# A change to a kernel

A Trainium2 kernel in Tile for eight cores. Each change is traced through the code before it is run; then its result is given, and at the end why.

## The inputs

From the reference program:

~~~python
kernel_name = 'mk_adj_resnorm_d1_adj_r2_d3861d'
~~~

The reference program's inputs, by name, type and shape, before any split over the cores:

~~~text
x: bfloat16 [32, 256, 128]
adj: bfloat16 [32, 256, 256]
L0_gnn_w_se: bfloat16 [3, 128]
L0_gnn_b_se: bfloat16 [3]
L0_gnn_conv1_w: bfloat16 [128, 128, 1]
L0_gnn_bn1_g: bfloat16 [128]
L0_gnn_bn1_b: bfloat16 [128]
L0_gnn_bn1_m: bfloat16 [128]
L0_gnn_bn1_v: bfloat16 [128]
L0_gnn_conv2_w: bfloat16 [128, 128, 17]
L0_gnn_bn2_g: bfloat16 [128]
L0_gnn_bn2_b: bfloat16 [128]
L0_gnn_bn2_m: bfloat16 [128]
L0_gnn_bn2_v: bfloat16 [128]
L0_gnn_w_msg: bfloat16 [128, 128]
L0_gnn_b_msg: bfloat16 [128]
L0_gnn_w_ih: bfloat16 [384, 256]
L0_gnn_b_ih: bfloat16 [384]
L0_gnn_w_hh: bfloat16 [384, 128]
L0_gnn_b_hh: bfloat16 [384]
~~~

## The kernel

This version passes the check below.

~~~python
import concourse.bass as bass
import concourse.tile as tile
from concourse import mybir
from concourse.libnrt import PhysicalAddress, get_dma_mask_from_physical, logical_to_physical_core_id
from concourse.masks import make_identity
ACT = mybir.ActivationFunctionType
ALU = mybir.AluOpType
AX = mybir.AxisListType
BF = mybir.dt.bfloat16
F32 = mybir.dt.float32
I32 = mybir.dt.int32
NB, N, D, TAPS = 4, 256, 128, 17
T = NB * N
EPS = 1e-5
def input_shard_spec():
    eight = ("core_a", "core_b", "hbm")
    return {"x": (eight, None, None), "adj": (eight, None, None)}
def kernel(tc, ins, outs):
    nc = tc.nc
    I = {k.replace("L0_gnn_", ""): v for k, v in ins.items()}
    out = outs[0]
    ET = mybir.EngineType
    with (
        tc.sbuf_pool(name="sb", bufs=1) as P,
        tc.tile_pool(name="ps", bufs=1, space=bass.MemoryType.PSUM) as PS,
        nc.allow_non_contiguous_dma("bias columns"),
    ):
        y = P.tile([128, NB, 2, D], BF, name="y")
        gather = [P.tile([128, 8, 2 * D], BF, name=f"gather{b}") for b in range(NB)]
        with tc.manual_schedule(engines={ET.PE, ET.Activation, ET.DVE, ET.Pool, ET.SP}):
            compute(tc, nc, I, P, PS, y, gather, out)
def compute(tc, nc, I, P, PS, y, gather, out):
    V = nc.vector
    col = lambda a: a.rearrange("(g p) -> p g", p=128)
    cb = P.tile([128, 16], BF, name="cb")
    xT = P.tile([128, T], BF, name="xT")
    nc.sync.dma_start_transpose(xT[:], I["x"].rearrange("b n d -> (b n) d"))
    wse3 = P.tile([128, 3], BF, name="wse3")
    nc.scalar.dma_start(out=wse3[:], in_=I["w_se"].rearrange("c d -> d c"))
    w2 = P.tile([128, D, TAPS], BF, name="w2")
    nc.scalar.dma_start(out=w2[:, 0:64, :], in_=I["conv2_w"][:, 0:64, :])
    nc.scalar.dma_start(out=cb[:, 6:7], in_=col(I["bn1_b"]))
    nc.scalar.dma_start(out=w2[:, 64:128, :], in_=I["conv2_w"][:, 64:128, :])
    ri = P.tile([128, 1], I32, name="ri")
    nc.gpsimd.iota(ri[:], [[0, 1]], base=0, channel_multiplier=1)
    nc.gpsimd.dma_start(out=cb[:, 0:1], in_=col(I["bn1_v"]))
    nc.gpsimd.dma_start(out=cb[:, 2:3], in_=col(I["bn1_g"]))
    nc.gpsimd.dma_start(out=cb[:, 4:5], in_=col(I["bn1_m"]))
    ident = P.tile([128, 128], BF, name="ident")
    make_identity(nc, ident[:])
    nc.gpsimd.dma_start(out=cb[:, 1:2], in_=col(I["bn2_v"]))
    w1T = P.tile([128, D], BF, name="w1T")
    nc.sync.dma_start_transpose(w1T[:], I["conv1_w"].rearrange("o i k -> o (i k)"))
    nc.sync.dma_start(out=cb[:, 5:6], in_=col(I["bn2_m"]))
    nc.sync.dma_start(out=cb[:, 7:8], in_=col(I["bn2_b"]))
    nc.sync.dma_start(out=cb[:, 3:4], in_=col(I["bn2_g"]))
    bmsg = P.tile([128, D], BF, name="bmsg")
    nc.sync.dma_start(out=bmsg[:], in_=I["b_msg"].rearrange("(r d) -> r d", r=1).broadcast_to([128, D]))
    wmT = P.tile([128, D], BF, name="wmT")
    nc.sync.dma_start_transpose(wmT[:], I["w_msg"][:, :])
    adjT = P.tile([128, 2, NB * N], BF, name="adjT")
    nc.sync.dma_start_transpose(adjT[:], I["adj"].rearrange("b n m -> (b n) m"))
    wa = P.tile([1, 1], F32, name="wa")
    nc.scalar.activation(wa[:], ident[0:1, 0:1], ACT.Exp)
    whT = P.tile([128, 3 * D], BF, name="whT")
    nc.sync.dma_start_transpose(whT[:], I["w_hh"][:, :])
    wiT = P.tile([128, 2, 3 * D], BF, name="wiT")
    nc.sync.dma_start_transpose(wiT[:], I["w_ih"][:, :])
    nc.sync.dma_start(out=cb[:, 8:11], in_=col(I["b_ih"]))
    nc.sync.dma_start(out=cb[:, 11:14], in_=col(I["b_hh"]))
    warm = P.tile([128, 512], BF, name="warm")
    V.memset(warm[:], -1.0)
    ones = P.tile([128, 128], BF, name="ones")
    nc.gpsimd.memset(ones[:], 1.0)
    mhalf = P.tile([128, 2], F32, name="mhalf")
    nc.gpsimd.memset(mhalf[:], -0.5)
    leps = P.tile([128, 1], F32, name="leps")
    nc.gpsimd.memset(leps[:], (EPS / D) ** 0.5)
    eps = P.tile([128, 1], F32, name="eps")
    nc.gpsimd.memset(eps[:], EPS)
    wp = PS.tile([128, 512], F32, name="wp", tag="c", bufs=2)
    def spin(n, cols=512):
        for _ in range(n):
            nc.tensor.matmul(wp[:, 0:cols], warm[:, 0:128], warm[:, 0:cols], start=True, stop=True)
    spin(6)
    rm = P.tile([128, 1], I32, name="rm")
    V.tensor_single_scalar(rm[:], ri[:], 31, op=ALU.bitwise_and)
    rf = P.tile([128, 1], F32, name="rf")
    V.tensor_copy(rf[:], rm[:])
    K = P.tile([128, 16], F32, name="K")
    kc = lambda i: K[:, i : i + 1]
    isS, g2, g5, g8, g11, neg, loN, cN, t1, cM, oneM, isS2 = [kc(i) for i in range(12)]
    V.tensor_single_scalar(isS, rf[:], 2.5, op=ALU.is_lt)
    V.tensor_single_scalar(g2, rf[:], 2.5, op=ALU.is_gt)
    V.tensor_single_scalar(g5, rf[:], 5.5, op=ALU.is_gt)
    V.tensor_single_scalar(g8, rf[:], 8.5, op=ALU.is_gt)
    V.tensor_single_scalar(g11, rf[:], 11.5, op=ALU.is_gt)
    V.tensor_scalar(neg, isS, 1.0, None, op0=ALU.subtract)
    V.tensor_sub(loN, g5, g8)
    V.tensor_sub(oneM, g2, g8)
    V.tensor_scalar(isS2, isS, 2.0, None, op0=ALU.mult)
    V.scalar_tensor_tensor(t1, g5, -1.0, loN, op0=ALU.mult, op1=ALU.subtract)
    V.tensor_scalar(cN, t1, 1.0, None, op0=ALU.add)
    V.scalar_tensor_tensor(t1, g11, -2.0, g8, op0=ALU.mult, op1=ALU.add)
    V.tensor_add(cM, t1, isS2)
    b1 = P.tile([128, 1], F32, name="b1")
    wS = P.tile([128, 11, 3], BF, name="wS")
    V.tensor_copy(wS[:], wse3[:].unsqueeze(1).broadcast_to([128, 11, 3]))
    wSf = wS[:].rearrange("p a c -> p (a c)")
    sp = PS.tile([128, N], F32, name="sp", tag="g", bufs=4)
    for b in range(NB):
        nc.tensor.matmul(sp[32 * b : 32 * b + 32, :], wSf[:, 0:32], xT[:, b * N : (b + 1) * N], start=True, stop=True)
    ve = P.tile([128, 2], F32, name="ve")
    rs = P.tile([128, 2], F32, name="rs")
    sc = P.tile([128, 2], F32, name="sc")
    bb = P.tile([128, 2], F32, name="bb")
    def bn_scale(i):
        k = slice(i, i + 1)
        nc.gpsimd.tensor_scalar(ve[:, k], cb[:, k], EPS, None, op0=ALU.add)
        nc.gpsimd.tensor_tensor(rs[:, k], ve[:, k], mhalf[:, k], op=ALU.pow)
        nc.gpsimd.tensor_mul(sc[:, k], cb[:, 2 + i : 3 + i], rs[:, k])
    bn_scale(0)
    nc.gpsimd.tensor_mul(b1[:], cb[:, 4:5], sc[:, 0:1])
    nc.gpsimd.tensor_sub(b1[:], cb[:, 6:7], b1[:])
    cen = P.tile([128, 128], BF, name="cen")
    V.tensor_scalar(cen[:], ident[:], -1.0 / D, None, op0=ALU.add)
    cen2 = P.tile([128, 128], BF, name="cen2")
    V.tensor_scalar(cen2[:], cen[:], 2.0, None, op0=ALU.mult)
    cenm = P.tile([128, 128], BF, name="cenm")
    V.tensor_scalar(cenm[:], cen[:], -1.0, None, op0=ALU.mult)
    h = P.tile([128, NB, 2, N // 2], BF, name="h")
    hp = []
    for i in range(2):
        p = PS.tile([128, 512], F32, name="p1", tag="g", bufs=4)
        nc.tensor.matmul(p[:], w1T[:], xT[:, i * 512 : (i + 1) * 512], start=True, stop=True)
        hp.append(p)
    def conv1_out(i):
        nc.scalar.activation(h[:, 2 * i : 2 * i + 2].rearrange("p b c j -> p b j c"), hp[i][:].rearrange("p (b j c) -> p b j c", b=2, c=2), ACT.Relu, bias=b1[:], scale=sc[:, 0:1])
    conv1_out(0)
    sb = P.tile([128, N], BF, name="sbf")
    V.tensor_copy(sb[:], sp[:])
    u = P.tile([128, N], BF, name="u")
    V.tensor_scalar(u[:], sb[:], neg, isS, op0=ALU.mult, op1=ALU.add)
    pq = P.tile([128, N], F32, name="pq")
    V.tensor_mul(pq[:], u[:], sb[:])
    fh = P.tile([128, N], BF, name="fh")
    tn = P.tile([128, N], F32, name="tn")
    tm = P.tile([128, N], F32, name="tm")
    V.tensor_copy(fh[:], pq[:])
    nc.gpsimd.tensor_scalar(tn[:], pq[:], loN, g8, op0=ALU.mult, op1=ALU.add)
    nc.gpsimd.tensor_scalar(tm[:], pq[:], g11, oneM, op0=ALU.mult, op1=ALU.add)
    bn_scale(1)
    nc.gpsimd.tensor_mul(bb[:, 1:2], cb[:, 5:6], sc[:, 1:2])
    nc.gpsimd.tensor_sub(bb[:, 1:2], cb[:, 7:8], bb[:, 1:2])
    gb = P.tile([128, 4], F32, name="gb")
    def gate_bias():
        nc.gpsimd.tensor_add(gb[:, 0:2], cb[:, 8:10], cb[:, 11:13])
        nc.gpsimd.tensor_scalar(gb[:, 1:2], gb[:, 1:2], -1.0, None, op0=ALU.mult)
        nc.gpsimd.tensor_copy(gb[:, 2:3], cb[:, 10:11])
        nc.gpsimd.tensor_copy(gb[:, 3:4], cb[:, 13:14])
    fn = P.tile([128, N], BF, name="fn")
    fm = P.tile([128, N], BF, name="fm")
    spin(1)
    w2T = P.tile([128, TAPS, D], BF, name="w2T")
    wP = P.tile([128, 9, D], BF, name="wP")
    wQ = P.tile([128, 9, D], BF, name="wQ")
    hs = P.tile([128, NB, N // 2], BF, name="hs")
    taps = list(range(0, TAPS, 2)) + list(range(1, TAPS, 2))
    for g, (k0, kn) in enumerate(((0, 3), (3, 3), (6, 3), (9, 4), (13, 4))):
        p = PS.tile([128, 4, D], BF, name="pw", **(dict(tag="t", bufs=2) if g < 2 else dict(tag="g", bufs=4)))
        for k in range(k0, k0 + kn):
            nc.tensor.transpose(p[:, k - k0, :], w2[:, :, taps[k]], ident[:])
        if g == 0:
            V.tensor_copy(w2T[:, k0 : k0 + kn, :], p[:, 0:kn, :])
            V.tensor_add(hs[:, 0:2], h[:, 0:2, 0, :], h[:, 0:2, 1, :])
        elif g == 2:
            V.tensor_copy(w2T[:, k0 : k0 + kn, :], p[:, 0:kn, :])
        else:
            nc.scalar.copy(w2T[:, k0 : k0 + kn, :], p[:, 0:kn, :])
    conv1_out(1)
    V.scalar_tensor_tensor(fn[:], fh[:], cN, tn[:], op0=ALU.mult, op1=ALU.add)
    V.scalar_tensor_tensor(fm[:], fh[:], cM, tm[:], op0=ALU.mult, op1=ALU.add)
    V.tensor_sub(wP[:, 0:4, :], w2T[:, 9:13, :], w2T[:, 0:4, :])
    V.tensor_sub(wP[:, 4:8, :], w2T[:, 13:17, :], w2T[:, 4:8, :])
    V.tensor_scalar(wP[:, 8, :], w2T[:, 8, :], -1.0, None, op0=ALU.mult)
    V.tensor_sub(wQ[:, 1:9, :], w2T[:, 9:17, :], w2T[:, 1:9, :])
    V.tensor_scalar(wQ[:, 0, :], w2T[:, 0, :], -1.0, None, op0=ALU.mult)
    xc = P.tile([128, T], BF, name="xc")
    conv_p = {}
    H = N // 2
    def conv2(b0, nb, part, between=None, at=1):
        bs = slice(b0, b0 + nb)
        if part == "T":
            conv_p[b0] = [PS.tile([128, nb, H], F32, name="pT", tag="c", bufs=2)]
        elif b0 == 3 or part == "P":
            pc = PS.tile([128, 2 if b0 < 3 else 1, nb, H], F32, name="p" + part, tag="c", bufs=2)
            conv_p[b0] += [pc[:, 0]] if b0 == 3 else [pc[:, 0], pc[:, 1], pc]
        if part == "T":
            dst, w, src = conv_p[b0][0][:], w2T, hs[:, bs, :]
        else:
            c = "PQ".index(part)
            dst, w, src = conv_p[b0][1 + c], (wP, wQ)[c], h[:, bs, 1 - c, :]
        for m in range(-4, 5):
            if m == at and between:
                between()
            lo, hi = max(0, -m), min(H, H - m)
            nc.tensor.matmul(dst[:, :, lo:hi], w[:, m + 4, :], src[:, :, lo + m : hi + m], start=(m == -4 and (b0 == 3 or part != "Q")), stop=(m == 4), skip_group_check=True)
    tx = {}
    def conv_t(b0, nb):
        t = P.tile([128, nb, H], F32, name="tsb", bufs=2)
        nc.scalar.activation(t[:], conv_p[b0][0][:], ACT.Identity, bias=bb[:, 1:2], scale=sc[:, 1:2])
        tx[b0] = P.tile([128, 2, nb, H], F32, name="tx", bufs=2)
        xv = xT[:, b0 * N : (b0 + nb) * N].rearrange("p (b j c) -> p c b j", b=nb, c=2)
        nc.gpsimd.tensor_add(tx[b0][:], xv, t[:].unsqueeze(1).broadcast_to([128, 2, nb, H]))
    def conv_out(b0, nb):
        xo = xc[:, b0 * N : (b0 + nb) * N].rearrange("p (b j c) -> p c b j", b=nb, c=2)
        a = P.tile([128, 2, nb, H], F32 if nb == 2 else BF, name=f"ca{nb}", bufs=2)
        V.scalar_tensor_tensor(a[:], conv_p[b0][3][:], sc[:, 1:2], tx[b0][:], op0=ALU.mult, op1=ALU.add)
        if nb == 2:
            nc.scalar.activation(xo, a[:], ACT.Relu)
        else:
            V.tensor_relu(xo, a[:])
    half = {}
    def conv_half(b, c):
        a = half[b, c] = P.tile([128, H], BF, name="cah", bufs=2)
        V.scalar_tensor_tensor(a[:], conv_p[b][1 + c][:, 0, :], sc[:, 1:2], tx[b][:, c, 0, :], op0=ALU.mult, op1=ALU.add)
    def half_out(b, c):
        V.tensor_relu(xc[:, b * N + c : (b + 1) * N : 2], half[b, c][:])
    msg = P.tile([128, 8, D], BF, name="msg")
    pm = []
    def messages():
        for i in range(2):
            p = PS.tile([128, 4, D], F32, name="pm", tag="t", bufs=2)
            for c in range(4):
                k = 4 * i + c
                nc.tensor.matmul(p[:, c, :], xT[:, k * 128 : (k + 1) * 128], wmT[:], start=(c == 0), stop=False, skip_group_check=True)
            pm.append(p)
    def msg_bias(i):
        row = slice(64 * i, 64 * i + 1)
        nc.tensor.matmul(pm[i][:], ones[row, :], bmsg[row, :].unsqueeze(1).broadcast_to([1, 4, D]), start=False, stop=True, skip_group_check=True)
        if i == 0:
            nc.scalar.activation(msg[:, 0:4, :], pm[0][:], ACT.Relu)
        else:
            V.tensor_relu(msg[:, 4:8, :], pm[1][:])
    xn = P.tile([128, T], BF, name="xn")
    am = P.tile([128, NB, 2, N], BF, name="am")
    def dist():
        ps = []
        for b in range(NB):
            p = PS.tile([128, 2, N], F32, name="pd", tag="g", bufs=4)
            ps.append(p)
        msg_bias(0)
        msg_bias(1)
        for mc in range(2):
            for b in range(NB):
                nc.tensor.matmul(
                    ps[b][:, mc, :],
                    fm[32 * b : 32 * b + 15, mc * 128 : (mc + 1) * 128],
                    fn[32 * b : 32 * b + 15, :],
                    start=True, stop=True,
                )
        for b in range(NB):
            e = P.tile([128, 2, N], BF, name="e", bufs=4)
            nc.scalar.activation(e[:], ps[b][:], ACT.Exp)
            V.tensor_mul(am[:, b], e[:], adjT[:, :, b * N : (b + 1) * N])
    def nmp(h):
        q = PS.tile([128, 2, N], F32, name="pn", tag="t", bufs=2)
        for i in range(2):
            b = 2 * h + i
            for mc in range(2):
                nc.tensor.matmul(q[:, i, :], msg[:, 2 * b + mc, :], am[:, b, mc, :], start=(i == 0 and mc == 0), stop=(mc == 1), skip_group_check=True)
        V.tensor_copy(xn[:, h * 512 : (h + 1) * 512], q[:].rearrange("p a n -> p (a n)"))
    G = lambda g: slice(g * D, (g + 1) * D)
    def mm(p, w, r, start, stop):
        nc.tensor.matmul(p, w, r, start=start, stop=stop, skip_group_check=True)
    class Piece:
        def __init__(self, b, c=None):
            self.b, self.c, self.g = b, c, None
            self.n = N if c is None else N // 2
            self.ts = slice(b * N, (b + 1) * N) if c is None else slice(b * N + c, (b + 1) * N, 2)
    def x_r(o):
        o.A = PS.tile([128, 2, o.n], F32, name="pA", tag="g", bufs=4)
        o.B = PS.tile([128, 2, o.n], F32, name="pB", tag="g", bufs=4)
        mm(o.A[:, 0, :], whT[:, G(0)], xT[:, o.ts], True, False)
        mm(o.A[:, 1, :], whT[:, G(2)], xT[:, o.ts], False, True)
    def x_z(o):
        mm(o.B[:, 1, :], whT[:, G(1)], xT[:, o.ts], True, False)
    def n_r(o):
        mm(o.A[:, 0, :], wiT[:, 1, G(0)], xn[:, o.ts], False, False)
    def n_z(o):
        mm(o.B[:, 1, :], wiT[:, 1, G(1)], xn[:, o.ts], False, False)
    def n_n(o):
        mm(o.B[:, 0, :], wiT[:, 1, G(2)], xn[:, o.ts], False, False)
    def post_r(o):
        mm(o.A[:, 0, :], wiT[:, 0, G(0)], xc[:, o.ts], False, True)
    def post_z(o):
        mm(o.B[:, 1, :], wiT[:, 0, G(1)], xc[:, o.ts], False, True)
    def post_n(o):
        mm(o.B[:, 0, :], wiT[:, 0, G(2)], xc[:, o.ts], False, True)
    def gru_x(o):
        x_r(o)
        x_z(o)
    def gru_n(o):
        n_r(o)
        n_n(o)
        n_z(o)
    def gru_post(o):
        post_r(o)
        post_z(o)
        post_n(o)
    def gate_r(o):
        o.r = P.tile([128, o.n], BF, name="r", bufs=2)
        nc.scalar.activation(o.r[:], o.A[:, 0, :], ACT.Sigmoid, bias=gb[:, 0:1])
    def gate_z(o):
        o.z = P.tile([128, o.n], BF, name="omz", bufs=2)
        nc.scalar.activation(o.z[:], o.B[:, 1, :], ACT.Sigmoid, bias=gb[:, 1:2], scale=-1.0)
    def gate(o):
        gate_r(o)
        gate_z(o)
    def rest(o, pe=False):
        o.v = P.tile([128, o.n], BF if pe else F32, name="vb" if pe else "v", bufs=2)
        V.scalar_tensor_tensor(o.v[:], o.A[:, 1, :], gb[:, 3:4], o.r[:], op0=ALU.add, op1=ALU.mult)
        if not pe:
            V.tensor_add(o.v[:], o.B[:, 0, :], o.v[:])
            o.pre = o.v[:]
    def rest_pe(o):
        mm(o.B[:, 0, :], ident[:], o.v[:], False, True)
        o.pre = o.B[:, 0, :]
    def cand(o):
        o.m = P.tile([128, o.n], BF, name="n", bufs=2)
        nc.scalar.activation(o.m[:], o.pre, ACT.Tanh, bias=gb[:, 2:3])
    def early(o):
        o.w = P.tile([128, o.n], BF, name="w", bufs=2)
        V.tensor_mul(o.w[:], o.z[:], xT[:, o.ts])
    def late(o):
        o.t = P.tile([128, o.n], BF, name="tt", bufs=2)
        V.tensor_mul(o.t[:], o.z[:], o.m[:])
    def blend(o):
        bd(o)
        bt(o)
    def bd(o):
        o.d = P.tile([128, o.n], BF, name="d", bufs=2)
        V.tensor_sub(o.d[:], o.m[:], xT[:, o.ts])
    def bt(o):
        o.t = P.tile([128, o.n], BF, name="tt", bufs=2)
        V.tensor_mul(o.t[:], o.z[:], o.d[:])
    def ln_x(o):
        if o.b == 3:
            o.qs = [PS.tile([128, D], F32, name="py", tag="c", bufs=2)[:] for i in range(2)]
        else:
            o.q = PS.tile([128, 2, D], F32, name="py", tag="t", bufs=2)
            o.qs = [o.q[:, i, :] for i in range(2)]
        for i in range(2):
            nc.tensor.matmul(o.qs[i], xT[:, o.b * N + i : (o.b + 1) * N : 2], cen2[:], start=(o.b == 3 or i == 0), stop=False, skip_group_check=True)
    x2 = P.tile([128, 2 * N], BF, name="x2")
    def total(o):
        o.s = P.tile([128, o.n], BF, name="s", bufs=2)
        V.tensor_add(o.s[:], x2[:, o.ts], o.t[:])
    def ln_s(o):
        o.q = PS.tile([128, 2, D], F32, name="py", tag="t", bufs=2)
        for i in range(2):
            nc.tensor.matmul(o.q[:, i, :], o.s[:, i::2], cen[:], start=(i == 0), stop=True, skip_group_check=True)
    def ln_w(o):
        for i in range(2):
            nc.tensor.matmul(o.qs[i], o.w[:, i::2], cenm[:], start=False, stop=False, skip_group_check=True)
    def ln_t(o):
        for i in range(2):
            nc.tensor.matmul(o.qs[i], o.t[:, i::2], cen[:], start=False, stop=True, skip_group_check=True)
    def ln_sq(o, i):
        if i == 0:
            o.ss = P.tile([128, 2], F32, name="ss", bufs=2)
        j = P.tile([128, D], BF, name="junk", bufs=2)
        nc.scalar.activation(j[:], o.q[:, i, :], ACT.Square, bias=leps[:], scale=D**-0.5, accum_out=o.ss[:, i : i + 1])
    def ln_pow(o, i=slice(0, 2)):
        if o.g is None:
            o.g = P.tile([128, 2], F32, name="gl", bufs=2)
        nc.gpsimd.tensor_tensor(o.g[:, i], o.ss[:, i], mhalf[:, i], op=ALU.pow)
    def ln_var(o):
        o.st = P.tile([128, 2, 6], F32, name="st")
        o.mv = P.tile([128, 2, 2], F32, name="mv")
        for i in range(2):
            V.bn_stats(o.st[:, i, :], o.qs[i])
        for i in range(2):
            V.bn_aggr(o.mv[:, i, :], o.st[:, i, :])
        o.g = P.tile([128, 2], F32, name="sd")
        nc.scalar.activation(o.g[:], o.mv[:, :, 1], ACT.Sqrt, bias=eps[:])
    def ln_root(o):
        V.reciprocal(o.g[:], o.g[:])
        V.tensor_scalar(y[:, o.b, 0, :], o.qs[0], o.g[:, 0:1], None, op0=ALU.mult)
        nc.scalar.activation(y[:, o.b, 1, :], o.qs[1], ACT.Copy, scale=o.g[:, 1:2])
    def ln_stat(o):
        for i in range(2):
            ln_sq(o, i)
        ln_pow(o)
    def ln_out(o):
        V.tensor_mul(y[:, o.b], o.q[:], o.g[:].unsqueeze(2).broadcast_to([128, 2, D]))
    conv2(0, 2, "T")
    conv_t(0, 2)
    messages()
    dist()
    conv2(0, 2, "P")
    nc.gpsimd.tensor_add(hs[:, 2:4], h[:, 2:4, 0, :], h[:, 2:4, 1, :])
    conv2(0, 2, "Q")
    gate_bias()
    nc.gpsimd.tensor_scalar(x2[:], xT[:, 0 : 2 * N], 2.0, None, op0=ALU.mult)
    nc.scalar.activation(wa[:], warm[0:1, 0:1], ACT.Sigmoid)
    conv_out(0, 2)
    nmp(0)
    nmp(1)
    with tc.collective(replica_groups=[list(range(8))], shared_outs=[g[:] for g in gather], sems=NB + 1) as cc:
        out_v = out.rearrange("(r b) (p c) d -> b p r (c d)", r=8, c=2)
        def arms(*engines):
            for arm in tc.SwitchCoreId(engines):
                rank = arm.logical % 8
                phys = lambda r: logical_to_physical_core_id(arm.logical - rank + r, arm.node_id_4, trn_type="TRN2")
                masks = [get_dma_mask_from_physical(phys(r), phys(0)) for r in range(1, 8)]
                yield rank, PhysicalAddress.from_phys(phys(0), node_id=arm.node_id_4), masks
        def push(b):
            for rank, root, masks in arms(mybir.EngineType.Pool):
                if rank:
                    mask = masks[rank - 1]
                    cc.remote_dma(gather[b][:, rank, :], y[:, b].rearrange("p c d -> p (c d)"), remote_sem=cc.sems[b], pid=root.pnc, routing_id=root.rid, dma_engine_mask=mask, local_sem=cc.sems[NB])
                    if b == NB - 1:
                        cc.wait_inc(cc.sems[NB], NB * bin(mask).count("1"), acquire_for_writing=[y[:]], block_collective=True)
                elif b == 0:
                    cc.wait_entry_barrier(synchronizes=[g[:] for g in gather])
        def own(b):
            for rank, root, masks in arms(mybir.EngineType.SP):
                if not rank:
                    nc.sync.dma_start(out=out_v[b, :, 0], in_=y[:, b].rearrange("p c d -> p (c d)"))
        def store(b):
            for rank, root, masks in arms(mybir.EngineType.Pool, mybir.EngineType.SP):
                if not rank:
                    cc.wait_inc(cc.sems[b], sum(bin(m).count("1") for m in masks), acquire=[gather[b][:]])
                    nc.sync.dma_start(out=out_v[b, :, 1:8], in_=gather[b][:, 1:8, :])
        o0, o1, o2, o3 = (Piece(b) for b in range(NB))
        gru_x(o0)
        gru_x(o1)
        gru_n(o0)
        gru_post(o0)
        gru_n(o1)
        gru_post(o1)
        gate(o0)
        rest(o0)
        gate(o1)
        rest(o1)
        conv2(2, 1, "T")
        conv_t(2, 1)
        conv2(2, 1, "P")
        conv2(2, 1, "Q")
        cand(o0)
        cand(o1)
        gru_x(o2)
        conv2(3, 1, "T")
        conv_t(3, 1)
        blend(o0)
        conv_out(2, 1)
        bd(o1)
        total(o0)
        bt(o1)
        gru_n(o2)
        post_r(o2)
        post_z(o2)
        gate(o2)
        total(o1)
        rest(o2, True)
        conv2(3, 1, "P", lambda: ln_s(o0))
        ln_stat(o0)
        conv2(3, 1, "Q", lambda: ln_s(o1), -2)
        post_n(o2)
        rest_pe(o2)
        ln_stat(o1)
        cand(o2)
        conv_half(3, 0)
        early(o2)
        conv_half(3, 1)
        half_out(3, 0)
        half_out(3, 1)
        x_r(o3)
        n_r(o3)
        x_z(o3)
        n_z(o3)
        ln_out(o0)
        own(0)
        push(0)
        late(o2)
        post_r(o3)
        gate_r(o3)
        n_n(o3)
        post_n(o3)
        post_z(o3)
        gate_z(o3)
        ln_x(o2)
        ln_w(o2)
        ln_t(o2)
        rest(o3, True)
        rest_pe(o3)
        ln_sq(o2, 0)
        ln_pow(o2, slice(0, 1))
        ln_sq(o2, 1)
        cand(o3)
        ln_out(o1)
        own(1)
        push(1)
        ln_pow(o2, slice(1, 2))
        store(0)
        nc.scalar.activation(wa[:], eps[0:1, :], ACT.Sqrt)
        early(o3)
        late(o3)
        ln_x(o3)
        ln_w(o3)
        ln_t(o3)
        ln_out(o2)
        push(2)
        own(2)
        store(1)
        ln_var(o3)
        ln_root(o3)
        push(3)
        store(2)
        own(3)
        store(3)
~~~

## The check

Each version is built for the chip and then run in the instruction-level simulator with its race detector on. The run must end, and the outputs must be finite and agree with the reference within bounds. A version can fail by a data race, a semaphore race, a deadlock, NaN or inf, wrong values, a read of memory that it has not written, or a refusal by the build. The simulator fills memory that was never written with NaN and refuses most reads of bytes that still belong to an earlier tile. Tile gives a tile its slot at its first write; tiles of one tag take their slots in the order in which the code first writes them, while other ready work may be reordered; a deadlock over slots is found when the kernel is built.

## Change 1, to the kernel above

~~~diff
--- before.py
+++ after.py
@@ -419,7 +419,7 @@
             for rank, root, masks in arms(mybir.EngineType.Pool):
                 if rank:
                     mask = masks[rank - 1]
-                    cc.remote_dma(gather[b][:, rank, :], y[:, b].rearrange("p c d -> p (c d)"), remote_sem=cc.sems[b], pid=root.pnc, routing_id=root.rid, dma_engine_mask=mask, local_sem=cc.sems[NB])
+                    cc.remote_dma(gather[b][:, rank, :] if not(b==3 and rank>=4) else gather[b][:, rank, 0:128], y[:, b].rearrange("p c d -> p (c d)") if not (b==3 and rank>=4) else y[:, b].rearrange("p c d -> p (c d)")[:,0:128], remote_sem=cc.sems[b], pid=root.pnc, routing_id=root.rid, dma_engine_mask=mask, local_sem=cc.sems[NB])
                     if b == NB - 1:
                         cc.wait_inc(cc.sems[NB], NB * bin(mask).count("1"), acquire_for_writing=[y[:]], block_collective=True)
                 elif b == 0:
~~~

### Trace

1. The diff has one hunk, in `push(b)`. For `b==3` and `rank>=4`, the `cc.remote_dma` destination becomes `gather[b][:, rank, 0:128]` instead of `gather[b][:, rank, :]`, and the source becomes the first 128 columns of `y[:, b].rearrange("p c d -> p (c d)")`. The semaphores `cc.sems[b]` and `cc.sems[NB]`, the mask and the routing are unaltered. No pool tag or PSUM bank is touched.

2. Shapes. `gather` tiles are `[128, 8, 2 * D]` in BF, so `gather[3][:, rank, :]` is [128, 256], 512 bytes per partition. The new slice is [128, 128], 256 bytes. `y` is `[128, NB, 2, D]`; `y[:, 3]` is [128, 2, 128], flattened to [128, 256]; `[:,0:128]` gives [128, 128], which is channel c=0. Source and destination agree in shape and dtype. The partition dimension stays 128 and the start offset is element-aligned. Nothing in these shapes is a reason for refusal.

3. Python evaluation. `rank` is `arm.logical % 8`, a Python integer, since `masks[rank - 1]` already indexes a list with it. `b` comes from the literal calls `push(0)` to `push(3)`. The conditional expressions are settled at build time: ranks 4 to 7 send half at b=3, ranks 1 to 3 send all, and b=0..2 stay whole.

4. Semaphores. Does a smaller transfer change the count that the root waits for? `store(b)` waits on `cc.sems[b]` for `sum(bin(m).count("1") for m in masks)`, and the sender waits on `cc.sems[NB]` for `NB * bin(mask).count("1")`. Both count engines in masks, not bytes. The partition dimension that would be split over engines is still 128. The mask argument is the same object, so the printed lines make the increments independent of the column count. How `remote_dma` divides its descriptors internally is not printed; the row count is the same in either form, so this gives no concrete stall.

5. Who writes `gather[3][:, 4:8, 128:256]` on the root? The tile is made once, by `P.tile([128, 8, 2 * D], BF, name=f"gather{b}")`, under its own name. Its only writers are the `cc.remote_dma` calls; no memset covers it. Root rank 0 takes the `elif b == 0` branch and only waits at the entry barrier. After the change, ranks 4, 5, 6 and 7 write columns 0:128 of their rows, and columns 128:256 get no writer on the root. That is 4 rows × 256 bytes on each of 128 partitions.

6. Who reads those bytes? `store(3)` issues `nc.sync.dma_start(out=out_v[b, :, 1:8], in_=gather[b][:, 1:8, :])`, which covers rows 1 to 7 with all 256 columns. The unwritten half-rows 4 to 7 lie inside it. `out_v` is `out.rearrange("(r b) (p c) d -> b p r (c d)", r=8, c=2)`, so columns 128:256 are odd positions of batch 3 of ranks 4 to 7.

7. Could an earlier trip have filled them? `push(0)` writes `gather[0]`, `push(1)` writes `gather[1]`, `push(2)` writes `gather[2]`: separate names in a `bufs=1` pool, hence separate slots. `gather[3]` holds nothing from them. `cc.wait_inc(..., acquire=[gather[b][:]])` orders the read after the pushes but writes no data. The bytes therefore remain as the simulator filled them, NaN.

8. Is the missing half harmless because the output there is already set? The sole writers of `out_v[3]` are `own(3)` for index 0 and `store(3)` for 1:8. `ln_root` does write `y[:, o.b, 1, :]` on each core, yet for ranks 4 to 7 at b=3 nothing carries that half to the root. The result is lost.

9. Ordering on the sender: `push(3)` follows `ln_root(o3)`, which writes both halves of `y[:, 3]`. The narrower source reads only channel 0, written by `V.tensor_scalar`, a subset of what was read before. The final wait with `acquire_for_writing=[y[:]]` is still there, so no new race appears.

10. Ranking. The certain fault is `store(3)` reading bytes of `gather[3]` without a writer, on every schedule. The read comes as the DMA's source, before any comparison of the output; those bytes are NaN fill, so if that read were let through, NaN would reach `out`. The check names a read of unwritten memory as its own failure, and that read is the earlier event. The forecast is a failure by a read of never-written memory, with NaN in the output as the next most likely label.

Verdict before the run: it reads memory that it has not written, or goes out of bounds (chance of passing: 3 in 100).

### Result

The version read memory that it had not written, or went out of bounds.

~~~text
concourse.bass_interp.WorkerFailure: Worker process crashed during simulation: 1 (exit code 1)
Worker 1 raised RuntimeError: Attempt to read data for sbuf tensor gather3_104 (id: 10) accessed memory that's partially uninitialized
~~~

## Why change 1 failed

Another version passed the same check. Against the failing version:

~~~diff
--- before.py
+++ after.py
@@ -28,6 +28,7 @@
         y = P.tile([128, NB, 2, D], BF, name="y")
         gather = [P.tile([128, 8, 2 * D], BF, name=f"gather{b}") for b in range(NB)]
         with tc.manual_schedule(engines={ET.PE, ET.Activation, ET.DVE, ET.Pool, ET.SP}):
+            nc.vector.memset(gather[3][:], 0.0)
             compute(tc, nc, I, P, PS, y, gather, out)
 def compute(tc, nc, I, P, PS, y, gather, out):
     V = nc.vector
@@ -419,7 +420,7 @@
             for rank, root, masks in arms(mybir.EngineType.Pool):
                 if rank:
                     mask = masks[rank - 1]
-                    cc.remote_dma(gather[b][:, rank, :] if not(b==3 and rank>=4) else gather[b][:, rank, 0:128], y[:, b].rearrange("p c d -> p (c d)") if not (b==3 and rank>=4) else y[:, b].rearrange("p c d -> p (c d)")[:,0:128], remote_sem=cc.sems[b], pid=root.pnc, routing_id=root.rid, dma_engine_mask=mask, local_sem=cc.sems[NB])
+                    cc.remote_dma(gather[b][:, rank, :] if not(b==3 and False) else gather[b][:, rank, 0:128], y[:, b].rearrange("p c d -> p (c d)") if not (b==3 and False) else y[:, b].rearrange("p c d -> p (c d)")[:,0:128], remote_sem=cc.sems[b], pid=root.pnc, routing_id=root.rid, dma_engine_mask=mask, local_sem=cc.sems[NB])
                     if b == NB - 1:
                         cc.wait_inc(cc.sems[NB], NB * bin(mask).count("1"), acquire_for_writing=[y[:]], block_collective=True)
                 elif b == 0:
~~~

In `push(3)`, ranks 4 to 7 send only `y[:, 3]` columns 0:128 into `gather[b][:, rank, 0:128]`. On the root, columns 128:256 of rows 4 to 7 of `gather[3]` then have no writer: 4 rows × 256 bytes on each of 128 partitions. Each `gather` tile has its own name, and rank 0 itself sends nothing. `store(3)` nevertheless reads `gather[b][:, 1:8, :]`, all 256 columns. The count is still reached, because the masks are unchanged, so the read goes ahead and meets memory never written. The message names `gather3_104` as "partially uninitialized", which fits half-filled rows; the message names no instruction, but the `dma_start` in `store(b)` is the only printed line that reads a `gather` tile, so the reader is `store(3)`.

The rule is the checker's, as the message shows it here: a `dma_start` that reads an SBUF tile must not touch unwritten bytes.

Replacing `rank>=4` by `False` in the second hunk makes ranks 4 to 7 send 256 columns again, as in the first kernel, which passed without the memset, and this cures the fault. The added memset would alone only hide it: zeros would go to the output in place of the c=1 rows.

A chip would be harmed too (not run): by the code, no other line carries those half-rows to `out`, so whatever SBUF held would be stored there.

The trace in hindsight. The forecast was right. Steps 5 and 6 decided it: no writer for columns 128:256 of rows 4 to 7, and a reader of rows 1:8 in full. The counts hold on recount: 256 columns of two bytes are 512 bytes, the slice 256 bytes. Step 4 left open how `remote_dma` divides its descriptors, which is not printed; the result shows the uninitialized read was met first, and the doubt was never needed. Step 10's choice of the read before NaN in the output is settled by the message. The trace named no second fault.

To carry over. When a change narrows a transfer into a gather buffer, compare the written slice with every later read of that buffer: a semaphore count taken from engine masks can be met all the same, as here, though fewer columns are sent.
